# A change to a kernel

A Trainium2 kernel in raw Bass. Each change is traced through the code before it is run; then its result is given, and at the end why.

## The inputs

The reference program's inputs, by name, type and shape:

~~~text
dense_ctx: float32 [1024, 16]
ids: int32 [1024, 32]
tbl_0: float32 [1000, 64]
tbl_1: float32 [125000, 64]
tbl_2: float32 [1000, 64]
tbl_3: float32 [1250, 64]
tbl_4: float32 [1000, 64]
tbl_5: float32 [125000, 64]
tbl_6: float32 [1250, 64]
tbl_7: float32 [1000, 64]
tbl_8: float32 [1250, 64]
tbl_9: float32 [1000, 64]
tbl_10: float32 [12500, 64]
tbl_11: float32 [1000, 64]
tbl_12: float32 [12500, 64]
tbl_13: float32 [1250, 64]
tbl_14: float32 [1250, 64]
tbl_15: float32 [1250, 64]
tbl_16: float32 [12500, 64]
tbl_17: float32 [125000, 64]
tbl_18: float32 [1000, 64]
tbl_19: float32 [1250, 64]
tbl_20: float32 [1000, 64]
tbl_21: float32 [12500, 64]
tbl_22: float32 [1000, 64]
tbl_23: float32 [1000, 64]
tbl_24: float32 [12500, 64]
tbl_25: float32 [1000, 64]
tbl_26: float32 [12500, 64]
tbl_27: float32 [1000, 64]
tbl_28: float32 [1250, 64]
tbl_29: float32 [12500, 64]
tbl_30: float32 [1000, 64]
tbl_31: float32 [1000, 64]
W_top1: float32 [512, 512]
b_top1: float32 [512]
W_top2: float32 [512, 256]
b_top2: float32 [256]
W_top3: float32 [256, 1]
L0_rec_kernel: float32 [64, 496, 64]
~~~

## The kernel

This version passes the check below.

~~~python
import concourse.bass as bass
from concourse import mybir
from contextlib import ExitStack
BATCH, FIELDS, EMBED, CTX = 1024, 32, 64, 16
H1, H2 = 512, 256
P = 128
BT = BATCH // P
HALVES = 2
HB = BATCH // HALVES
FIRST = [0] * (FIELDS + 1)
for _c in range(1, FIELDS):
    FIRST[_c + 1] = FIRST[_c] + (_c + 1) // 2
TILES = FIRST[FIELDS]
BANK_TILES = P // 2
BANKS = TILES // BANK_TILES
GROUP = 4
FIELD_OF = [c for c in range(1, FIELDS) for _ in range((c + 1) // 2)]
SPARE = [c for c in range(1, FIELDS, 2)]
CHUNK = 8
CHUNKS = TILES // CHUNK
K_SLOTS, RAW_SLOTS = 4, 2
ROW_SLOTS = 3
MOV_SLOTS = 2
PSUM_SLOTS = 2
PROD_SLOTS = 8
PAIR_AHEAD, SPLIT_AHEAD = 7, 5
GATHER_BOUND = 12
def pair_at(c):
    if c <= GATHER_BOUND:
        return FIRST[c] - 1
    return max(FIRST[c] - PAIR_AHEAD, FIRST[c - 1] + 1) - 1
def split_at(c):
    if c <= GATHER_BOUND:
        return FIRST[c] - 1
    return max(FIRST[c] - SPLIT_AHEAD, FIRST[c - 1] + 1) - 1
def lo_at(c):
    return min(split_at(c) + 1, FIRST[c] - 1)
def chunk_at(k):
    return -1 if k < K_SLOTS else CHUNK * (k - K_SLOTS + 1) + 1
def pairs_until(c):
    return c // 2 + 1
def build(nc, ids, tables, kmat, ctx_t, w1, b1, w2, b2, w3, out):
    f32, f32r, i32 = mybir.dt.float32, mybir.dt.float32r, mybir.dt.int32
    ALU, ACT = mybir.AluOpType, mybir.ActivationFunctionType
    ctx = ExitStack()
    with ctx:
        def sb(name, shape, dt=f32):
            return ctx.enter_context(nc.sbuf_tensor(name, shape, dt))
        def sem(name):
            return ctx.enter_context(nc.semaphore(name))
        idx = sb("idx", [P, BT * FIELDS], i32)
        rows = sb("rows", [P, ROW_SLOTS, BT, 2, EMBED])
        twice = sb("twice", [P, MOV_SLOTS, BT, 2, EMBED])
        k_raw = sb("k_raw", [P, RAW_SLOTS, CHUNK * P])
        k_split = sb("k_split", [P, K_SLOTS, CHUNK * P], f32r)
        mov_hi = sb("mov_hi", [P, MOV_SLOTS, BATCH], f32r)
        mov_lo = sb("mov_lo", [P, MOV_SLOTS, BATCH], f32r)
        pairs = sb("pairs", [P, FIELDS // 2, BATCH])
        prod = sb("prod", [P, PROD_SLOTS, BATCH])
        z = sb("z", [P, BANKS, BATCH])
        ctx_rows = sb("ctx_rows", [P, BANKS, BATCH])
        ident = sb("ident", [P, P])
        pick = sb("pick", [P, 62])
        w1_sb = sb("w1_sb", [P, BANKS, H1])
        w2_sb = sb("w2_sb", [P, H1 // P, H2])
        w3_sb = sb("w3_sb", [P, H2 // P])
        b1_sb = sb("b1_sb", [P, H1 // P])
        b2_sb = sb("b2_sb", [P, H2 // P])
        y_sb = sb("y_sb", [1, BATCH])
        h1 = prod[:, 0:4, :]
        h2 = prod[:, 4:6, :]
        psum = ctx.enter_context(nc.psum_tensor("psum", [P, 8, HB], f32))
        tile_ps = [psum[:, 2 * s:2 * s + 2, :] for s in range(PSUM_SLOTS)]
        turn_ps = psum[:, 4:6, :].rearrange("p h b -> p (h b)")
        z_ps = psum[:, 6:8, :]
        idx_loaded = sem("idx_loaded")
        rows_loaded = [sem(f"rows_loaded{s}") for s in range(2 * ROW_SLOTS)]
        raw_loaded = [sem(f"raw_loaded{s}") for s in range(RAW_SLOTS)]
        weights_loaded = sem("weights_loaded")
        ctx_zeroed = sem("ctx_zeroed")
        ctx_loaded = sem("ctx_loaded")
        ident_blank = sem("ident_blank")
        pick_blank = sem("pick_blank")
        consts_set = sem("consts_set")
        k_hi_done = sem("k_hi_done")
        k_lo_done = sem("k_lo_done")
        doubled = sem("doubled")
        pair_turned = sem("pair_turned")
        field_turned = sem("field_turned")
        pair_done = sem("pair_done")
        mov_hi_done = sem("mov_hi_done")
        mov_lo_done = sem("mov_lo_done")
        tile_done = sem("tile_done")
        prod_done = sem("prod_done")
        summed = sem("summed")
        z_done = sem("z_done")
        h1_ps_done = sem("h1_ps_done")
        h1_done = sem("h1_done")
        h2_ps_done = sem("h2_ps_done")
        h2_done = sem("h2_done")
        y_ps_done = sem("y_ps_done")
        y_done = sem("y_done")
        stored = sem("stored")
        block = ctx.enter_context(nc.Block())
        @block.sync
        def _(sp):
            sp.dma_start(idx[:, :], ids).then_inc(idx_loaded, 16)
            for k in range(CHUNKS):
                if k >= RAW_SLOTS:
                    sp.wait_ge(k_lo_done, k - RAW_SLOTS + 1)
                for half in range(2):
                    sp.dma_start(k_raw[64 * half:64 * half + 64, k % RAW_SLOTS, :],
                                 kmat[:, k * CHUNK * P:(k + 1) * CHUNK * P]).then_inc(raw_loaded[k % RAW_SLOTS], 16)
                if k == 3:
                    for dst, src in ((w1_sb[:, :, :], w1.rearrange("(k p) f -> p k f", p=P)),
                                     (w2_sb[:, :, :], w2.rearrange("(k p) f -> p k f", p=P)),
                                     (w3_sb[:, :], w3), (b1_sb[:, :], b1), (b2_sb[:, :], b2)):
                        sp.dma_start(dst, src).then_inc(weights_loaded, 16)
                    sp.wait_ge(ctx_zeroed, 1)
                    for n, c in enumerate(SPARE):
                        tile = FIRST[c + 1] - 1
                        row = 32 * (tile % GROUP) + 2 * (tile % BANK_TILES // GROUP) + 1
                        sp.dma_start(ctx_rows[row:row + 1, tile // BANK_TILES, :],
                                     ctx_t[n:n + 1, :]).then_inc(ctx_loaded, 16)
            sp.wait_ge(y_done, HALVES)
            sp.dma_start(out.rearrange("b one -> one b"), y_sb[:, :]).then_inc(stored, 16)
            sp.wait_ge(stored, 16)
        @block.gpsimd
        def _(pool):
            nc.gpsimd.memset(ident[:, :], 0.0).then_inc(ident_blank, 1)
            pool.wait_ge(ident_blank, 1)
            nc.gpsimd.affine_select(out=ident[:, :], in_=ident[:, :], compare_op=ALU.not_equal, fill=1.0, base=0,
                                    pattern=[[-1, P]], channel_multiplier=1).then_inc(consts_set, 1)
            pool.wait_ge(idx_loaded, 16)
            for f in range(FIELDS):
                if f >= 2 * ROW_SLOTS:
                    before = f - 2 * ROW_SLOTS
                    pool.wait_ge(pair_turned, pairs_until(before))
                    if before:
                        pool.wait_ge(doubled, before)
                for t in range(BT):
                    nc.gpsimd.indirect_dma_start(
                        out=rows[:, f // 2 % ROW_SLOTS, t, f % 2, :], out_offset=None, in_=tables[f],
                        in_offset=bass.IndirectOffsetOnAxis(ap=idx[:, f * BT + t:f * BT + t + 1], axis=0),
                    ).then_inc(rows_loaded[f % (2 * ROW_SLOTS)], 16)
        @block.tensor
        def _(pe):
            def transpose_pair(c):
                for f in (c - 1, c):
                    pe.wait_ge(rows_loaded[f % (2 * ROW_SLOTS)], 16 * BT * (f // (2 * ROW_SLOTS) + 1))
                if c > 1:
                    pe.wait_ge(mov_lo_done, c - 1)
                for t in range(BT):
                    two_fields = rows[:, c // 2 % ROW_SLOTS, t, :, :].rearrange("p f j -> p (f j)")
                    last = nc.tensor.transpose(turn_ps[:, t * P:(t + 1) * P], two_fields, ident[:, :])
                last.then_inc(pair_turned, 1)
            def transpose_field(c):
                pe.wait_ge(doubled, c)
                if c % 2:
                    pe.wait_ge(pair_done, pairs_until(c))
                else:
                    pe.wait_ge(mov_lo_done, c - 1)
                for t in range(BT):
                    same_field = twice[:, c % MOV_SLOTS, t, :, :].rearrange("p f j -> p (f j)")
                    last = nc.tensor.transpose(turn_ps[:, t * P:(t + 1) * P], same_field, ident[:, :])
                last.then_inc(field_turned, 1)
            def prepare(after):
                for c in range(1, FIELDS):
                    if c % 2 and pair_at(c) == after:
                        transpose_pair(c)
                    if split_at(c) == after:
                        transpose_field(c)
            def sum_group(group, half):
                bank_first = group % (BANK_TILES // GROUP) == 0
                if bank_first:
                    pe.wait_ge(z_done, HALVES * (group // (BANK_TILES // GROUP)))
                t = group % (BANK_TILES // GROUP)
                pe.wait_ge(prod_done, GROUP * (group + 1))
                for g in range(GROUP):
                    last = nc.tensor.matmul(z_ps[32 * g:32 * g + 32, half, :], pick[:, 30 - 2 * t:62 - 2 * t],
                                            prod[:, (GROUP * group + g) % PROD_SLOTS, half * HB:(half + 1) * HB],
                                            start=bank_first, stop=t == BANK_TILES // GROUP - 1)
                last.then_inc(summed, 1)
            pe.wait_ge(consts_set, 3)
            prepare(-1)
            for n in range(TILES):
                c = FIELD_OF[n]
                if n == FIRST[c]:
                    pe.wait_ge(mov_lo_done, c)
                if n % CHUNK == 0:
                    pe.wait_ge(k_lo_done, n // CHUNK + 1)
                if n >= PSUM_SLOTS:
                    pe.wait_ge(prod_done, n - PSUM_SLOTS + 1)
                k_tile = k_split[:, n // CHUNK % K_SLOTS, n % CHUNK * P:(n % CHUNK + 1) * P]
                for half in range(HALVES):
                    b = slice(half * HB, (half + 1) * HB)
                    nc.tensor.matmul(tile_ps[n % PSUM_SLOTS][:, half, :], k_tile, mov_hi[:, c % MOV_SLOTS, b],
                                     start=True, stop=False)
                    last = nc.tensor.matmul(tile_ps[n % PSUM_SLOTS][:, half, :], k_tile, mov_lo[:, c % MOV_SLOTS, b],
                                            start=False, stop=True)
                last.then_inc(tile_done, 1)
                if n % GROUP in (1, 3) and n >= GROUP:
                    sum_group(n // GROUP - 1, n % GROUP // 2)
                prepare(n)
            for half in range(HALVES):
                sum_group(TILES // GROUP - 1, half)
            pe.wait_ge(weights_loaded, 5 * 16)
            pe.wait_ge(z_done, HALVES * BANKS)
            pe.wait_ge(prod_done, TILES)
            for half in range(HALVES):
                b = slice(half * HB, (half + 1) * HB)
                for m in range(H1 // P):
                    for k in range(BANKS):
                        last = nc.tensor.matmul(psum[:, 4 * half + m, :], w1_sb[:, k, m * P:(m + 1) * P], z[:, k, b],
                                                start=k == 0, stop=k == BANKS - 1)
                    last.then_inc(h1_ps_done, 1)
            for half in range(HALVES):
                b = slice(half * HB, (half + 1) * HB)
                pe.wait_ge(h1_done, H1 // P * (half + 1))
                for m in range(H2 // P):
                    for k in range(H1 // P):
                        last = nc.tensor.matmul(psum[:, 4 * half + m, :], w2_sb[:, k, m * P:(m + 1) * P], h1[:, k, b],
                                                start=k == 0, stop=k == H1 // P - 1)
                    last.then_inc(h2_ps_done, 1)
            for half in range(HALVES):
                b = slice(half * HB, (half + 1) * HB)
                pe.wait_ge(h2_done, H2 // P * (half + 1))
                for k in range(H2 // P):
                    last = nc.tensor.matmul(psum[0:1, 4 * half + 2, :], w3_sb[:, k:k + 1], h2[:, k, b],
                                            start=k == 0, stop=k == H2 // P - 1)
                last.then_inc(y_ps_done, 1)
        @block.scalar
        def _(act):
            def round_chunk(k):
                act.wait_ge(raw_loaded[k % RAW_SLOTS], 32 * (k // RAW_SLOTS + 1))
                if k >= K_SLOTS:
                    act.wait_ge(tile_done, CHUNK * (k - K_SLOTS + 1))
                nc.scalar.copy(k_split[:, k % K_SLOTS, :], k_raw[:, k % RAW_SLOTS, :]).then_inc(k_hi_done, 1)
            def double_field(c):
                act.wait_ge(rows_loaded[c % (2 * ROW_SLOTS)], 16 * BT * (c // (2 * ROW_SLOTS) + 1))
                if c > MOV_SLOTS:
                    act.wait_ge(field_turned, c - MOV_SLOTS)
                field = rows[:, c // 2 % ROW_SLOTS, :, c % 2, :]
                nc.scalar.copy(twice[:, c % MOV_SLOTS, :, :, :],
                               field.unsqueeze(2).broadcast_to([P, BT, 2, EMBED])).then_inc(doubled, 1)
            def keep_pair(c):
                act.wait_ge(pair_turned, pairs_until(c))
                nc.scalar.copy(pairs[:, c // 2, :], turn_ps).then_inc(pair_done, 1)
            def round_field(c):
                act.wait_ge(field_turned, c)
                if c > MOV_SLOTS:
                    act.wait_ge(tile_done, FIRST[c - MOV_SLOTS + 1])
                nc.scalar.copy(mov_hi[:, c % MOV_SLOTS, :], turn_ps).then_inc(mov_hi_done, 1)
            for n in range(-1, TILES):
                for k in range(CHUNKS):
                    if chunk_at(k) - 2 == n or (n == -1 and chunk_at(k) == -1):
                        round_chunk(k)
                for c in range(1, FIELDS):
                    if pair_at(c) == n:
                        double_field(c)
                    if c % 2 and pair_at(c) == n:
                        keep_pair(c)
                    if split_at(c) == n:
                        round_field(c)
            for half in range(HALVES):
                b = slice(half * HB, (half + 1) * HB)
                for m in range(H1 // P):
                    act.wait_ge(h1_ps_done, H1 // P * half + m + 1)
                    nc.scalar.activation(h1[:, m, b], psum[:, 4 * half + m, :], ACT.Relu,
                                         bias=b1_sb[:, m:m + 1]).then_inc(h1_done, 1)
            for half in range(HALVES):
                b = slice(half * HB, (half + 1) * HB)
                for m in range(H2 // P):
                    act.wait_ge(h2_ps_done, H2 // P * half + m + 1)
                    nc.scalar.activation(h2[:, m, b], psum[:, 4 * half + m, :], ACT.Relu,
                                         bias=b2_sb[:, m:m + 1]).then_inc(h2_done, 1)
            for half in range(HALVES):
                act.wait_ge(y_ps_done, half + 1)
                nc.scalar.copy(y_sb[:, half * HB:(half + 1) * HB], psum[0:1, 4 * half + 2, :]).then_inc(y_done, 1)
        @block.vector
        def _(dve):
            def finish_chunk(k):
                dve.wait_ge(k_hi_done, k + 1)
                lo = k_split[64:128, k % K_SLOTS, :]
                nc.vector.tensor_tensor(lo, k_raw[64:128, k % RAW_SLOTS, :], lo.bitcast(f32),
                                        ALU.subtract).then_inc(k_lo_done, 1)
            def finish_field(c):
                dve.wait_ge(mov_hi_done, c)
                nc.vector.tensor_tensor(mov_lo[:, c % MOV_SLOTS, :], turn_ps, mov_hi[:, c % MOV_SLOTS, :].bitcast(f32),
                                        ALU.subtract).then_inc(mov_lo_done, 1)
            def read_bank(bank):
                groups = HALVES * BANK_TILES // GROUP * (bank + 1)
                for half in range(HALVES):
                    b = slice(half * HB, (half + 1) * HB)
                    dve.wait_ge(summed, groups - 1 + half)
                    nc.vector.tensor_tensor(z[:, bank, b], z_ps[:, half, :], ctx_rows[:, bank, b],
                                            ALU.add).then_inc(z_done, 1)
            nc.vector.memset(pick[:, :], 0.0).then_inc(pick_blank, 1)
            dve.wait_ge(pick_blank, 1)
            nc.vector.memset(pick[0:64, 30:31], 1.0).then_inc(consts_set, 1)
            nc.vector.memset(pick[64:128, 31:32], 1.0).then_inc(consts_set, 1)
            nc.vector.memset(ctx_rows[:, :, :], 0.0).then_inc(ctx_zeroed, 1)
            for n in range(-1, TILES):
                if n >= 0:
                    c = FIELD_OF[n]
                    k = n - FIRST[c]
                    dve.wait_ge(tile_done, n + 1)
                    if n == FIRST[c] and c % 2:
                        dve.wait_ge(pair_done, pairs_until(c))
                    if n >= PROD_SLOTS:
                        dve.wait_ge(summed, HALVES * ((n - PROD_SLOTS) // GROUP + 1))
                    nc.vector.tensor_tensor(prod[:, n % PROD_SLOTS, :],
                                            tile_ps[n % PSUM_SLOTS].rearrange("p h b -> p (h b)"), pairs[:, k, :],
                                            ALU.mult).then_inc(prod_done, 1)
                for k in range(CHUNKS):
                    if chunk_at(k) == n:
                        finish_chunk(k)
                for c in range(1, FIELDS):
                    if lo_at(c) == n:
                        finish_field(c)
                if n % BANK_TILES == GROUP - 1 and n > GROUP:
                    if n < 2 * BANK_TILES:
                        dve.wait_ge(ctx_loaded, 16 * len(SPARE))
                    read_bank(n // BANK_TILES - 1)
            read_bank(BANKS - 1)
def kernel(ids, dense_ctx, W_top1, b_top1, W_top2, b_top2, W_top3, L0_rec_kernel, **tables):
    import numpy as np
    import concourse.bacc as bacc
    from concourse.bass_utils import run_bass_kernel_spmd
    slots, spare = [], []
    for c in range(1, FIELDS):
        for r in range(c + c % 2):
            if r < c:
                slots.append(r * FIELDS - r * (r + 1) // 2 + c - r - 1)
            else:
                spare.append(len(slots))
                slots.append(-1)
    kept = np.array([s for s, p in enumerate(slots) if p >= 0])
    pair = np.array([p for p in slots if p >= 0])
    K = np.asarray(L0_rec_kernel)
    kmat = np.zeros((EMBED, len(slots), EMBED), K.dtype)
    kmat[:, kept] = K[:, pair]
    tile = np.arange(len(slots)) // 2
    place = P * (tile // BANK_TILES) + 32 * (tile % GROUP) + 2 * (tile % BANK_TILES // GROUP) + np.arange(len(slots)) % 2
    W1 = np.asarray(W_top1)
    w1 = np.zeros_like(W1)
    w1[place[kept]] = W1[pair]
    w1[place[np.array(spare)]] = W1[len(pair):]
    arrays = {
        "ids": np.ascontiguousarray(np.asarray(ids).reshape(BT, P, FIELDS).transpose(1, 2, 0).reshape(P, FIELDS * BT)),
        "kmat": kmat.reshape(EMBED, -1),
        "ctx_t": np.ascontiguousarray(np.asarray(dense_ctx).T),
        "w1": w1,
        "b1": np.ascontiguousarray(np.asarray(b_top1).reshape(-1, P).T),
        "w2": np.ascontiguousarray(np.asarray(W_top2)),
        "b2": np.ascontiguousarray(np.asarray(b_top2).reshape(-1, P).T),
        "w3": np.ascontiguousarray(np.asarray(W_top3).reshape(-1, P).T),
    }
    for f in range(FIELDS):
        arrays[f"tbl_{f}"] = np.ascontiguousarray(np.asarray(tables[f"tbl_{f}"]))
    nc = bacc.Bacc("TRN2", target_bir_lowering=False, num_devices=1)
    ap = {name: nc.dram_tensor(f"{name}_dram", a.shape, mybir.dt.from_np(a.dtype), kind="ExternalInput").ap()
          for name, a in arrays.items()}
    out = nc.dram_tensor("y_dram", (BATCH, 1), mybir.dt.float32, kind="ExternalOutput").ap()
    build(nc, ap["ids"], [ap[f"tbl_{f}"] for f in range(FIELDS)], ap["kmat"], ap["ctx_t"],
          ap["w1"], ap["b1"], ap["w2"], ap["b2"], ap["w3"], out)
    result = run_bass_kernel_spmd(nc, [{f"{name}_dram": a for name, a in arrays.items()}], core_ids=[0])
    return result.results[0]["y_dram"]
~~~

## The check

Each version is built for the chip and then run in the instruction-level simulator with its race detector on. The run must end, and the outputs must be finite and agree with the reference within bounds. A version can fail by a data race, a semaphore race, a deadlock, NaN or inf, wrong values, a read of memory that it has not written, or a refusal by the build. The simulator fills memory that was never written with NaN and refuses most reads of bytes that still belong to an earlier tile.

## Change 1, to the kernel above

~~~diff
--- before.py
+++ after.py
@@ -14,31 +14,85 @@
 BANK_TILES = P // 2
 BANKS = TILES // BANK_TILES
 GROUP = 4
-FIELD_OF = [c for c in range(1, FIELDS) for _ in range((c + 1) // 2)]
+BANK_GROUPS = BANK_TILES // 4
+GROUP = 4
+GROUPS = TILES // GROUP
 SPARE = [c for c in range(1, FIELDS, 2)]
+HT = BT // HALVES
+C0 = 20
 CHUNK = 8
 CHUNKS = TILES // CHUNK
-K_SLOTS, RAW_SLOTS = 4, 2
+K_SLOTS = -(-FIRST[C0] // CHUNK)
+RAW_SLOTS = 2
 ROW_SLOTS = 3
 MOV_SLOTS = 2
-PSUM_SLOTS = 2
+PSUM_SLOTS = 3
 PROD_SLOTS = 8
-PAIR_AHEAD, SPLIT_AHEAD = 7, 5
-GATHER_BOUND = 12
-def pair_at(c):
-    if c <= GATHER_BOUND:
-        return FIRST[c] - 1
-    return max(FIRST[c] - PAIR_AHEAD, FIRST[c - 1] + 1) - 1
-def split_at(c):
-    if c <= GATHER_BOUND:
-        return FIRST[c] - 1
-    return max(FIRST[c] - SPLIT_AHEAD, FIRST[c - 1] + 1) - 1
-def lo_at(c):
-    return min(split_at(c) + 1, FIRST[c] - 1)
-def chunk_at(k):
-    return -1 if k < K_SLOTS else CHUNK * (k - K_SLOTS + 1) + 1
-def pairs_until(c):
-    return c // 2 + 1
+STEPS = ([(c, (0,)) for c in range(1, C0)] + [(c, (1,)) for c in range(1, C0)]
+         + [(c, (0, 1)) for c in range(C0, FIELDS)])
+LOADS = ([(f, (0,)) for f in range(C0)] + [(f, (1,)) for f in range(C0)]
+         + [(f, (0, 1)) for f in range(C0, FIELDS)])
+LOAD_OF = [LOADS.index(step) for step in STEPS]
+UNITS = [(s, n) for s, (c, _) in enumerate(STEPS) for n in range(FIRST[c], FIRST[c + 1])]
+UNIT_OF = {(n, h): u for u, (s, n) in enumerate(UNITS) for h in STEPS[s][1]}
+FIRST_UNIT = [next(u for u, (s, _) in enumerate(UNITS) if s == step) for step in range(len(STEPS))] + [len(UNITS)]
+CHUNK_FIRST = [min(u for u, (_, n) in enumerate(UNITS) if n // CHUNK == k) for k in range(CHUNKS)]
+CHUNK_LAST = [max(u for u, (_, n) in enumerate(UNITS) if n // CHUNK == k) for k in range(CHUNKS)]
+def plan():
+    after = [[] for _ in range(len(UNITS) + 8)]
+    def put(u, *step):
+        after[max(u, 0)].append(step)
+    for s, (c, halves) in enumerate(STEPS):
+        first, before = FIRST_UNIT[s], FIRST_UNIT[max(s - 1, 0)] + 1
+        waits_for_gather = len(halves) == 1 and c <= (PACED[halves[0]])
+        pair_lead, field_lead, lo_lead = (0, 0, 0) if waits_for_gather else LEAD[len(halves)]
+        at = max(first - pair_lead, min(before, first))
+        put(at, "double", s)
+        if c % 2:
+            put(at, "pair", s)
+        at = max(first - field_lead, min(before, first))
+        put(at, "field", s)
+        put(max(first - lo_lead, at), "lo", s)
+    for k in range(CHUNKS):
+        at = CHUNK_FIRST[k] - CHUNK_LEAD
+        if k >= K_SLOTS:
+            at = max(at, CHUNK_LAST[k - K_SLOTS] + 2)
+        put(at, "round", k)
+        put(max(at + 2, 0) if at > 0 else 0, "finish", k)
+    for g in range(GROUPS):
+        for h in range(HALVES):
+            u = UNIT_OF[GROUP * g + GROUP - 1, h]
+            both = len(STEPS[UNITS[u][0]][1]) == 2
+            u += 3 if h == 0 or not both else 5
+            put(min(u, len(UNITS)), "sum", g, h)
+            if g % BANK_GROUPS == BANK_GROUPS - 1:
+                put(min(u, len(UNITS)), "read", g // BANK_GROUPS, h)
+    order = []
+    for u in range(len(after)):
+        order += after[u]
+        if u < len(UNITS):
+            order.append(("tile", u))
+    return order
+PACED = (14, 14)
+LEAD = {1: (12, 9, 8), 2: (8, 6, 5)}
+CHUNK_LEAD = 20
+ORDER = plan()
+NUMBER = {}
+for _step in ORDER:
+    NUMBER[_step] = sum(1 for k in NUMBER if k[0] == _step[0]) + 1
+PSUM_USES = [step for step in ORDER if step[0] in ("tile", "pair", "field")]
+PSUM_SLOT = {step: n % PSUM_SLOTS for n, step in enumerate(PSUM_USES)}
+CTX_TILES = [FIRST[c + 1] - 1 for c in SPARE]
+assert [k[1] for k in ORDER if k[0] == "field"] == list(range(len(STEPS)))
+assert [k[1] for k in ORDER if k[0] == "finish"] == list(range(CHUNKS))
+def pairs_until(load):
+    return load // 2 + 1
+def steps_until(load):
+    return sum(1 for n in LOAD_OF if n <= load)
+def rows_count(load):
+    return 16 * HT * sum(len(LOADS[n][1]) for n in range(load % (2 * ROW_SLOTS), load + 1, 2 * ROW_SLOTS))
+def spans(halves):
+    return slice(halves[0] * HB, (halves[-1] + 1) * HB)
 def build(nc, ids, tables, kmat, ctx_t, w1, b1, w2, b2, w3, out):
     f32, f32r, i32 = mybir.dt.float32, mybir.dt.float32r, mybir.dt.int32
     ALU, ACT = mybir.AluOpType, mybir.ActivationFunctionType
@@ -50,7 +104,7 @@
             return ctx.enter_context(nc.semaphore(name))
         idx = sb("idx", [P, BT * FIELDS], i32)
         rows = sb("rows", [P, ROW_SLOTS, BT, 2, EMBED])
-        twice = sb("twice", [P, MOV_SLOTS, BT, 2, EMBED])
+        twice = sb("twice", [P, BT, 2, EMBED])
         k_raw = sb("k_raw", [P, RAW_SLOTS, CHUNK * P])
         k_split = sb("k_split", [P, K_SLOTS, CHUNK * P], f32r)
         mov_hi = sb("mov_hi", [P, MOV_SLOTS, BATCH], f32r)
@@ -58,27 +112,30 @@
         pairs = sb("pairs", [P, FIELDS // 2, BATCH])
         prod = sb("prod", [P, PROD_SLOTS, BATCH])
         z = sb("z", [P, BANKS, BATCH])
-        ctx_rows = sb("ctx_rows", [P, BANKS, BATCH])
         ident = sb("ident", [P, P])
         pick = sb("pick", [P, 62])
-        w1_sb = sb("w1_sb", [P, BANKS, H1])
-        w2_sb = sb("w2_sb", [P, H1 // P, H2])
         w3_sb = sb("w3_sb", [P, H2 // P])
         b1_sb = sb("b1_sb", [P, H1 // P])
         b2_sb = sb("b2_sb", [P, H2 // P])
-        y_sb = sb("y_sb", [1, BATCH])
+        w1_sb = k_raw[:, :, :].rearrange("p s (k f) -> p (s k) f", f=H1)
+        w2_sb = rows[:, :, :, :, :].rearrange("p s t f j -> p (s t f j)")[:, 0:H1 // P * H2].rearrange(
+            "p (k f) -> p k f", f=H2)
         h1 = prod[:, 0:4, :]
         h2 = prod[:, 4:6, :]
+        y_sb = prod[0:1, 6, :]
         psum = ctx.enter_context(nc.psum_tensor("psum", [P, 8, HB], f32))
-        tile_ps = [psum[:, 2 * s:2 * s + 2, :] for s in range(PSUM_SLOTS)]
-        turn_ps = psum[:, 4:6, :].rearrange("p h b -> p (h b)")
-        z_ps = psum[:, 6:8, :]
+        z_ps = psum[:, 2 * PSUM_SLOTS:2 * PSUM_SLOTS + HALVES, :]
+        def slot(step, width):
+            s = 2 * PSUM_SLOT[step]
+            return psum[:, s:s + 2, :].rearrange("p h b -> p (h b)")[:, 0:width]
         idx_loaded = sem("idx_loaded")
         rows_loaded = [sem(f"rows_loaded{s}") for s in range(2 * ROW_SLOTS)]
         raw_loaded = [sem(f"raw_loaded{s}") for s in range(RAW_SLOTS)]
-        weights_loaded = sem("weights_loaded")
-        ctx_zeroed = sem("ctx_zeroed")
+        small_loaded = sem("small_loaded")
+        w1_loaded = sem("w1_loaded")
+        w2_loaded = sem("w2_loaded")
         ctx_loaded = sem("ctx_loaded")
+        last_ctx_loaded = sem("last_ctx_loaded")
         ident_blank = sem("ident_blank")
         pick_blank = sem("pick_blank")
         consts_set = sem("consts_set")
@@ -104,129 +161,159 @@
         block = ctx.enter_context(nc.Block())
         @block.sync
         def _(sp):
-            sp.dma_start(idx[:, :], ids).then_inc(idx_loaded, 16)
-            for k in range(CHUNKS):
-                if k >= RAW_SLOTS:
-                    sp.wait_ge(k_lo_done, k - RAW_SLOTS + 1)
+            def load_chunk(k):
                 for half in range(2):
                     sp.dma_start(k_raw[64 * half:64 * half + 64, k % RAW_SLOTS, :],
                                  kmat[:, k * CHUNK * P:(k + 1) * CHUNK * P]).then_inc(raw_loaded[k % RAW_SLOTS], 16)
-                if k == 3:
-                    for dst, src in ((w1_sb[:, :, :], w1.rearrange("(k p) f -> p k f", p=P)),
-                                     (w2_sb[:, :, :], w2.rearrange("(k p) f -> p k f", p=P)),
-                                     (w3_sb[:, :], w3), (b1_sb[:, :], b1), (b2_sb[:, :], b2)):
-                        sp.dma_start(dst, src).then_inc(weights_loaded, 16)
-                    sp.wait_ge(ctx_zeroed, 1)
-                    for n, c in enumerate(SPARE):
-                        tile = FIRST[c + 1] - 1
-                        row = 32 * (tile % GROUP) + 2 * (tile % BANK_TILES // GROUP) + 1
-                        sp.dma_start(ctx_rows[row:row + 1, tile // BANK_TILES, :],
-                                     ctx_t[n:n + 1, :]).then_inc(ctx_loaded, 16)
+            sp.dma_start(idx[:, :], ids).then_inc(idx_loaded, 16)
+            for k in range(RAW_SLOTS):
+                load_chunk(k)
+            for dst, src in ((w3_sb[:, :], w3), (b1_sb[:, :], b1), (b2_sb[:, :], b2)):
+                sp.dma_start(dst, src).then_inc(small_loaded, 16)
+            for step in ORDER:
+                if step[0] == "finish" and step[1] + RAW_SLOTS < CHUNKS:
+                    sp.wait_ge(k_lo_done, step[1] + 1)
+                    load_chunk(step[1] + RAW_SLOTS)
+                if step[0] == "read":
+                    bank, h = step[1:]
+                    sp.wait_ge(z_done, NUMBER[step])
+                    for n, tile in enumerate(CTX_TILES):
+                        if tile // BANK_TILES == bank:
+                            row = 32 * (tile % GROUP) + 2 * (tile % BANK_TILES // GROUP) + 1
+                            sp.dma_start(z[row:row + 1, bank, spans((h,))], ctx_t[n:n + 1, spans((h,))]).then_inc(
+                                last_ctx_loaded if bank == BANKS - 1 else ctx_loaded, 16)
+                    if bank == BANKS - 2 and h == HALVES - 1:
+                        sp.wait_ge(pair_turned, pairs_until(len(LOADS) - 1))
+                        sp.wait_ge(doubled, len(STEPS))
+                        sp.dma_start(w2_sb, w2.rearrange("(k p) f -> p k f", p=P)).then_inc(w2_loaded, 16)
+                if step == ("finish", CHUNKS - 1):
+                    sp.wait_ge(k_lo_done, CHUNKS)
+                    sp.dma_start(w1_sb, w1.rearrange("(k p) f -> p k f", p=P)).then_inc(w1_loaded, 16)
             sp.wait_ge(y_done, HALVES)
-            sp.dma_start(out.rearrange("b one -> one b"), y_sb[:, :]).then_inc(stored, 16)
+            sp.dma_start(out.rearrange("b one -> one b"), y_sb).then_inc(stored, 16)
             sp.wait_ge(stored, 16)
         @block.gpsimd
         def _(pool):
+            def gather(load):
+                f, halves = LOADS[load]
+                before = load - 2 * ROW_SLOTS
+                if before >= 0:
+                    pool.wait_ge(pair_turned, pairs_until(before))
+                    if steps_until(before):
+                        pool.wait_ge(doubled, steps_until(before))
+                for h in halves:
+                    for t in range(h * HT, (h + 1) * HT):
+                        nc.gpsimd.indirect_dma_start(
+                            out=rows[:, load // 2 % ROW_SLOTS, t, load % 2, :], out_offset=None, in_=tables[f],
+                            in_offset=bass.IndirectOffsetOnAxis(ap=idx[:, f * BT + t:f * BT + t + 1], axis=0),
+                        ).then_inc(rows_loaded[load % (2 * ROW_SLOTS)], 16)
+            pool.wait_ge(idx_loaded, 16)
+            gather(0)
+            gather(1)
             nc.gpsimd.memset(ident[:, :], 0.0).then_inc(ident_blank, 1)
             pool.wait_ge(ident_blank, 1)
             nc.gpsimd.affine_select(out=ident[:, :], in_=ident[:, :], compare_op=ALU.not_equal, fill=1.0, base=0,
                                     pattern=[[-1, P]], channel_multiplier=1).then_inc(consts_set, 1)
-            pool.wait_ge(idx_loaded, 16)
-            for f in range(FIELDS):
-                if f >= 2 * ROW_SLOTS:
-                    before = f - 2 * ROW_SLOTS
-                    pool.wait_ge(pair_turned, pairs_until(before))
-                    if before:
-                        pool.wait_ge(doubled, before)
-                for t in range(BT):
-                    nc.gpsimd.indirect_dma_start(
-                        out=rows[:, f // 2 % ROW_SLOTS, t, f % 2, :], out_offset=None, in_=tables[f],
-                        in_offset=bass.IndirectOffsetOnAxis(ap=idx[:, f * BT + t:f * BT + t + 1], axis=0),
-                    ).then_inc(rows_loaded[f % (2 * ROW_SLOTS)], 16)
+            for load in range(2, 2 * ROW_SLOTS):
+                gather(load)
+            for step in ORDER:
+                if step[0] == "field":
+                    load = LOAD_OF[step[1]]
+                    for n in ((load - 1, load) if load % 2 else ()):
+                        if n + 2 * ROW_SLOTS < len(LOADS):
+                            gather(n + 2 * ROW_SLOTS)
         @block.tensor
         def _(pe):
-            def transpose_pair(c):
-                for f in (c - 1, c):
-                    pe.wait_ge(rows_loaded[f % (2 * ROW_SLOTS)], 16 * BT * (f // (2 * ROW_SLOTS) + 1))
-                if c > 1:
-                    pe.wait_ge(mov_lo_done, c - 1)
-                for t in range(BT):
-                    two_fields = rows[:, c // 2 % ROW_SLOTS, t, :, :].rearrange("p f j -> p (f j)")
-                    last = nc.tensor.transpose(turn_ps[:, t * P:(t + 1) * P], two_fields, ident[:, :])
+            def wait_slot(step):
+                n = PSUM_USES.index(step) - PSUM_SLOTS
+                if n >= 0:
+                    done = {"tile": prod_done, "pair": pair_done, "field": mov_lo_done}[PSUM_USES[n][0]]
+                    pe.wait_ge(done, NUMBER[PSUM_USES[n]])
+            def transpose_pair(step):
+                load, halves = LOAD_OF[step[1]], STEPS[step[1]][1]
+                for n in (load - 1, load):
+                    pe.wait_ge(rows_loaded[n % (2 * ROW_SLOTS)], rows_count(n))
+                wait_slot(step)
+                for n, t in enumerate(range(halves[0] * HT, (halves[-1] + 1) * HT)):
+                    two_fields = rows[:, load // 2 % ROW_SLOTS, t, :, :].rearrange("p f j -> p (f j)")
+                    last = nc.tensor.transpose(slot(step, BATCH)[:, n * P:(n + 1) * P], two_fields, ident[:, :])
                 last.then_inc(pair_turned, 1)
-            def transpose_field(c):
-                pe.wait_ge(doubled, c)
-                if c % 2:
-                    pe.wait_ge(pair_done, pairs_until(c))
-                else:
-                    pe.wait_ge(mov_lo_done, c - 1)
-                for t in range(BT):
-                    same_field = twice[:, c % MOV_SLOTS, t, :, :].rearrange("p f j -> p (f j)")
-                    last = nc.tensor.transpose(turn_ps[:, t * P:(t + 1) * P], same_field, ident[:, :])
+            def transpose_field(step):
+                pe.wait_ge(doubled, step[1] + 1)
+                wait_slot(step)
+                for n in range(HT * len(STEPS[step[1]][1])):
+                    same_field = twice[:, n, :, :].rearrange("p f j -> p (f j)")
+                    last = nc.tensor.transpose(slot(step, BATCH)[:, n * P:(n + 1) * P], same_field, ident[:, :])
                 last.then_inc(field_turned, 1)
-            def prepare(after):
-                for c in range(1, FIELDS):
-                    if c % 2 and pair_at(c) == after:
-                        transpose_pair(c)
-                    if split_at(c) == after:
-                        transpose_field(c)
-            def sum_group(group, half):
-                bank_first = group % (BANK_TILES // GROUP) == 0
-                if bank_first:
-                    pe.wait_ge(z_done, HALVES * (group // (BANK_TILES // GROUP)))
-                t = group % (BANK_TILES // GROUP)
-                pe.wait_ge(prod_done, GROUP * (group + 1))
-                for g in range(GROUP):
-                    last = nc.tensor.matmul(z_ps[32 * g:32 * g + 32, half, :], pick[:, 30 - 2 * t:62 - 2 * t],
-                                            prod[:, (GROUP * group + g) % PROD_SLOTS, half * HB:(half + 1) * HB],
-                                            start=bank_first, stop=t == BANK_TILES // GROUP - 1)
+            def make_tile(step):
+                u = step[1]
+                s, tile = UNITS[u]
+                halves = STEPS[s][1]
+                if u == FIRST_UNIT[s]:
+                    pe.wait_ge(mov_lo_done, s + 1)
+                if u == CHUNK_FIRST[tile // CHUNK]:
+                    pe.wait_ge(k_lo_done, tile // CHUNK + 1)
+                wait_slot(step)
+                k_tile = k_split[:, tile // CHUNK % K_SLOTS, tile % CHUNK * P:(tile % CHUNK + 1) * P]
+                for n in range(len(halves)):
+                    b = slice(n * HB, (n + 1) * HB)
+                    nc.tensor.matmul(slot(step, BATCH)[:, b], k_tile, mov_hi[:, s % MOV_SLOTS, b],
+                                     start=True, stop=False)
+                    last = nc.tensor.matmul(slot(step, BATCH)[:, b], k_tile, mov_lo[:, s % MOV_SLOTS, b],
+                                            start=False, stop=True)
+                last.then_inc(tile_done, 1)
+            def sum_group(step):
+                group, h = step[1:]
+                t = group % BANK_GROUPS
+                if t == 0 and group:
+                    pe.wait_ge(z_done, NUMBER["read", group // BANK_GROUPS - 1, h])
+                units = [UNIT_OF[GROUP * group + g, h] for g in range(GROUP)]
+                pe.wait_ge(prod_done, units[-1] + 1)
+                for g, u in enumerate(units):
+                    n = STEPS[UNITS[u][0]][1].index(h)
+                    last = nc.tensor.matmul(z_ps[32 * g:32 * g + 32, h, :], pick[:, 30 - 2 * t:62 - 2 * t],
+                                            prod[:, u % PROD_SLOTS, n * HB:(n + 1) * HB],
+                                            start=t == 0, stop=t == BANK_GROUPS - 1)
                 last.then_inc(summed, 1)
             pe.wait_ge(consts_set, 3)
-            prepare(-1)
-            for n in range(TILES):
-                c = FIELD_OF[n]
-                if n == FIRST[c]:
-                    pe.wait_ge(mov_lo_done, c)
-                if n % CHUNK == 0:
-                    pe.wait_ge(k_lo_done, n // CHUNK + 1)
-                if n >= PSUM_SLOTS:
-                    pe.wait_ge(prod_done, n - PSUM_SLOTS + 1)
-                k_tile = k_split[:, n // CHUNK % K_SLOTS, n % CHUNK * P:(n % CHUNK + 1) * P]
-                for half in range(HALVES):
-                    b = slice(half * HB, (half + 1) * HB)
-                    nc.tensor.matmul(tile_ps[n % PSUM_SLOTS][:, half, :], k_tile, mov_hi[:, c % MOV_SLOTS, b],
-                                     start=True, stop=False)
-                    last = nc.tensor.matmul(tile_ps[n % PSUM_SLOTS][:, half, :], k_tile, mov_lo[:, c % MOV_SLOTS, b],
-                                            start=False, stop=True)
-                last.then_inc(tile_done, 1)
-                if n % GROUP in (1, 3) and n >= GROUP:
-                    sum_group(n // GROUP - 1, n % GROUP // 2)
-                prepare(n)
+            for step in ORDER:
+                if step[0] == "pair":
+                    transpose_pair(step)
+                if step[0] == "field":
+                    transpose_field(step)
+                if step[0] == "tile":
+                    make_tile(step)
+                if step[0] == "sum":
+                    sum_group(step)
+            def layer1(half, m, k):
+                return nc.tensor.matmul(psum[:, 4 * half + m, :], w1_sb[:, k, m * P:(m + 1) * P],
+                                        z[:, k, spans((half,))], start=k == 0, stop=k == BANKS - 1)
+            pe.wait_ge(w1_loaded, 16)
+            pe.wait_ge(prod_done, len(UNITS))
+            pe.wait_ge(ctx_loaded, 16 * HALVES * sum(t // BANK_TILES < BANKS - 1 for t in CTX_TILES))
+            for m in range(H1 // P):
+                for k in range(BANKS - 1):
+                    layer1(0, m, k)
+            pe.wait_ge(last_ctx_loaded, 16 * HALVES * sum(t // BANK_TILES == BANKS - 1 for t in CTX_TILES))
+            for m in range(H1 // P):
+                layer1(0, m, BANKS - 1).then_inc(h1_ps_done, 1)
+            for m in range(H1 // P):
+                for k in range(BANKS):
+                    last = layer1(1, m, k)
+                last.then_inc(h1_ps_done, 1)
+            pe.wait_ge(w2_loaded, 16)
+            pe.wait_ge(small_loaded, 3 * 16)
             for half in range(HALVES):
-                sum_group(TILES // GROUP - 1, half)
-            pe.wait_ge(weights_loaded, 5 * 16)
-            pe.wait_ge(z_done, HALVES * BANKS)
-            pe.wait_ge(prod_done, TILES)
-            for half in range(HALVES):
-                b = slice(half * HB, (half + 1) * HB)
-                for m in range(H1 // P):
-                    for k in range(BANKS):
-                        last = nc.tensor.matmul(psum[:, 4 * half + m, :], w1_sb[:, k, m * P:(m + 1) * P], z[:, k, b],
-                                                start=k == 0, stop=k == BANKS - 1)
-                    last.then_inc(h1_ps_done, 1)
-            for half in range(HALVES):
-                b = slice(half * HB, (half + 1) * HB)
                 pe.wait_ge(h1_done, H1 // P * (half + 1))
                 for m in range(H2 // P):
                     for k in range(H1 // P):
-                        last = nc.tensor.matmul(psum[:, 4 * half + m, :], w2_sb[:, k, m * P:(m + 1) * P], h1[:, k, b],
-                                                start=k == 0, stop=k == H1 // P - 1)
+                        last = nc.tensor.matmul(psum[:, 4 * half + m, :], w2_sb[:, k, m * P:(m + 1) * P],
+                                                h1[:, k, spans((half,))], start=k == 0, stop=k == H1 // P - 1)
                     last.then_inc(h2_ps_done, 1)
             for half in range(HALVES):
-                b = slice(half * HB, (half + 1) * HB)
                 pe.wait_ge(h2_done, H2 // P * (half + 1))
                 for k in range(H2 // P):
-                    last = nc.tensor.matmul(psum[0:1, 4 * half + 2, :], w3_sb[:, k:k + 1], h2[:, k, b],
+                    last = nc.tensor.matmul(psum[0:1, 4 * half + 2, :], w3_sb[:, k:k + 1], h2[:, k, spans((half,))],
                                             start=k == 0, stop=k == H2 // P - 1)
                 last.then_inc(y_ps_done, 1)
         @block.scalar
@@ -234,49 +321,57 @@
             def round_chunk(k):
                 act.wait_ge(raw_loaded[k % RAW_SLOTS], 32 * (k // RAW_SLOTS + 1))
                 if k >= K_SLOTS:
-                    act.wait_ge(tile_done, CHUNK * (k - K_SLOTS + 1))
+                    act.wait_ge(tile_done, CHUNK_LAST[k - K_SLOTS] + 1)
                 nc.scalar.copy(k_split[:, k % K_SLOTS, :], k_raw[:, k % RAW_SLOTS, :]).then_inc(k_hi_done, 1)
-            def double_field(c):
-                act.wait_ge(rows_loaded[c % (2 * ROW_SLOTS)], 16 * BT * (c // (2 * ROW_SLOTS) + 1))
-                if c > MOV_SLOTS:
-                    act.wait_ge(field_turned, c - MOV_SLOTS)
-                field = rows[:, c // 2 % ROW_SLOTS, :, c % 2, :]
-                nc.scalar.copy(twice[:, c % MOV_SLOTS, :, :, :],
-                               field.unsqueeze(2).broadcast_to([P, BT, 2, EMBED])).then_inc(doubled, 1)
-            def keep_pair(c):
-                act.wait_ge(pair_turned, pairs_until(c))
-                nc.scalar.copy(pairs[:, c // 2, :], turn_ps).then_inc(pair_done, 1)
-            def round_field(c):
-                act.wait_ge(field_turned, c)
-                if c > MOV_SLOTS:
-                    act.wait_ge(tile_done, FIRST[c - MOV_SLOTS + 1])
-                nc.scalar.copy(mov_hi[:, c % MOV_SLOTS, :], turn_ps).then_inc(mov_hi_done, 1)
-            for n in range(-1, TILES):
-                for k in range(CHUNKS):
-                    if chunk_at(k) - 2 == n or (n == -1 and chunk_at(k) == -1):
-                        round_chunk(k)
-                for c in range(1, FIELDS):
-                    if pair_at(c) == n:
-                        double_field(c)
-                    if c % 2 and pair_at(c) == n:
-                        keep_pair(c)
-                    if split_at(c) == n:
-                        round_field(c)
+            def double_field(s):
+                load, halves = LOAD_OF[s], STEPS[s][1]
+                act.wait_ge(rows_loaded[load % (2 * ROW_SLOTS)], rows_count(load))
+                if s:
+                    act.wait_ge(field_turned, s)
+                tiles = HT * len(halves)
+                field = rows[:, load // 2 % ROW_SLOTS, halves[0] * HT:(halves[-1] + 1) * HT, load % 2, :]
+                nc.scalar.copy(twice[:, 0:tiles, :, :],
+                               field.unsqueeze(2).broadcast_to([P, tiles, 2, EMBED])).then_inc(doubled, 1)
+            def keep_pair(step):
+                c, halves = STEPS[step[1]]
+                act.wait_ge(pair_turned, NUMBER[step])
+                nc.scalar.copy(pairs[:, c // 2, spans(halves)], slot(step, HB * len(halves))).then_inc(pair_done, 1)
+            def round_field(step):
+                s = step[1]
+                act.wait_ge(field_turned, s + 1)
+                if s >= MOV_SLOTS:
+                    act.wait_ge(tile_done, FIRST_UNIT[s - MOV_SLOTS + 1])
+                width = HB * len(STEPS[s][1])
+                nc.scalar.copy(mov_hi[:, s % MOV_SLOTS, 0:width], slot(step, width)).then_inc(mov_hi_done, 1)
+            def read_bank(step):
+                bank, h = step[1:]
+                act.wait_ge(summed, NUMBER["sum", BANK_GROUPS * (bank + 1) - 1, h])
+                nc.scalar.copy(z[:, bank, spans((h,))], z_ps[:, h, :]).then_inc(z_done, 1)
+            for step in ORDER:
+                if step[0] == "round":
+                    round_chunk(step[1])
+                if step[0] == "double":
+                    double_field(step[1])
+                if step[0] == "pair":
+                    keep_pair(step)
+                if step[0] == "field":
+                    round_field(step)
+                if step[0] == "read":
+                    read_bank(step)
+            act.wait_ge(small_loaded, 3 * 16)
             for half in range(HALVES):
-                b = slice(half * HB, (half + 1) * HB)
                 for m in range(H1 // P):
                     act.wait_ge(h1_ps_done, H1 // P * half + m + 1)
-                    nc.scalar.activation(h1[:, m, b], psum[:, 4 * half + m, :], ACT.Relu,
+                    nc.scalar.activation(h1[:, m, spans((half,))], psum[:, 4 * half + m, :], ACT.Relu,
                                          bias=b1_sb[:, m:m + 1]).then_inc(h1_done, 1)
             for half in range(HALVES):
-                b = slice(half * HB, (half + 1) * HB)
                 for m in range(H2 // P):
                     act.wait_ge(h2_ps_done, H2 // P * half + m + 1)
-                    nc.scalar.activation(h2[:, m, b], psum[:, 4 * half + m, :], ACT.Relu,
+                    nc.scalar.activation(h2[:, m, spans((half,))], psum[:, 4 * half + m, :], ACT.Relu,
                                          bias=b2_sb[:, m:m + 1]).then_inc(h2_done, 1)
             for half in range(HALVES):
                 act.wait_ge(y_ps_done, half + 1)
-                nc.scalar.copy(y_sb[:, half * HB:(half + 1) * HB], psum[0:1, 4 * half + 2, :]).then_inc(y_done, 1)
+                nc.scalar.copy(y_sb[:, spans((half,))], psum[0:1, 4 * half + 2, :]).then_inc(y_done, 1)
         @block.vector
         def _(dve):
             def finish_chunk(k):
@@ -284,45 +379,36 @@
                 lo = k_split[64:128, k % K_SLOTS, :]
                 nc.vector.tensor_tensor(lo, k_raw[64:128, k % RAW_SLOTS, :], lo.bitcast(f32),
                                         ALU.subtract).then_inc(k_lo_done, 1)
-            def finish_field(c):
-                dve.wait_ge(mov_hi_done, c)
-                nc.vector.tensor_tensor(mov_lo[:, c % MOV_SLOTS, :], turn_ps, mov_hi[:, c % MOV_SLOTS, :].bitcast(f32),
+            def finish_field(s):
+                dve.wait_ge(mov_hi_done, s + 1)
+                width = HB * len(STEPS[s][1])
+                hi = mov_hi[:, s % MOV_SLOTS, 0:width].bitcast(f32)
+                nc.vector.tensor_tensor(mov_lo[:, s % MOV_SLOTS, 0:width], slot(("field", s), width), hi,
                                         ALU.subtract).then_inc(mov_lo_done, 1)
-            def read_bank(bank):
-                groups = HALVES * BANK_TILES // GROUP * (bank + 1)
-                for half in range(HALVES):
-                    b = slice(half * HB, (half + 1) * HB)
-                    dve.wait_ge(summed, groups - 1 + half)
-                    nc.vector.tensor_tensor(z[:, bank, b], z_ps[:, half, :], ctx_rows[:, bank, b],
-                                            ALU.add).then_inc(z_done, 1)
+            def multiply(step):
+                u = step[1]
+                s, tile = UNITS[u]
+                c, halves = STEPS[s]
+                dve.wait_ge(tile_done, u + 1)
+                if u == FIRST_UNIT[s] and c % 2:
+                    dve.wait_ge(pair_done, NUMBER["pair", s])
+                if u >= PROD_SLOTS:
+                    old_step, old_tile = UNITS[u - PROD_SLOTS]
+                    dve.wait_ge(summed, NUMBER["sum", old_tile // GROUP, STEPS[old_step][1][-1]])
+                width = HB * len(halves)
+                nc.vector.tensor_tensor(prod[:, u % PROD_SLOTS, 0:width], slot(step, width),
+                                        pairs[:, tile - FIRST[c], spans(halves)], ALU.mult).then_inc(prod_done, 1)
             nc.vector.memset(pick[:, :], 0.0).then_inc(pick_blank, 1)
             dve.wait_ge(pick_blank, 1)
             nc.vector.memset(pick[0:64, 30:31], 1.0).then_inc(consts_set, 1)
             nc.vector.memset(pick[64:128, 31:32], 1.0).then_inc(consts_set, 1)
-            nc.vector.memset(ctx_rows[:, :, :], 0.0).then_inc(ctx_zeroed, 1)
-            for n in range(-1, TILES):
-                if n >= 0:
-                    c = FIELD_OF[n]
-                    k = n - FIRST[c]
-                    dve.wait_ge(tile_done, n + 1)
-                    if n == FIRST[c] and c % 2:
-                        dve.wait_ge(pair_done, pairs_until(c))
-                    if n >= PROD_SLOTS:
-                        dve.wait_ge(summed, HALVES * ((n - PROD_SLOTS) // GROUP + 1))
-                    nc.vector.tensor_tensor(prod[:, n % PROD_SLOTS, :],
-                                            tile_ps[n % PSUM_SLOTS].rearrange("p h b -> p (h b)"), pairs[:, k, :],
-                                            ALU.mult).then_inc(prod_done, 1)
-                for k in range(CHUNKS):
-                    if chunk_at(k) == n:
-                        finish_chunk(k)
-                for c in range(1, FIELDS):
-                    if lo_at(c) == n:
-                        finish_field(c)
-                if n % BANK_TILES == GROUP - 1 and n > GROUP:
-                    if n < 2 * BANK_TILES:
-                        dve.wait_ge(ctx_loaded, 16 * len(SPARE))
-                    read_bank(n // BANK_TILES - 1)
-            read_bank(BANKS - 1)
+            for step in ORDER:
+                if step[0] == "finish":
+                    finish_chunk(step[1])
+                if step[0] == "lo":
+                    finish_field(step[1])
+                if step[0] == "tile":
+                    multiply(step)
 def kernel(ids, dense_ctx, W_top1, b_top1, W_top2, b_top2, W_top3, L0_rec_kernel, **tables):
     import numpy as np
     import concourse.bacc as bacc
~~~

### Trace

**Step 1. Hunks in order.**
- Constants: `FIELD_OF`, `pair_at` and similar go. `STEPS`, `LOADS`, `UNITS` and `plan()` arrive, with `K_SLOTS = -(-FIRST[C0] // CHUNK)` and `PSUM_SLOTS = 3`.
- Buffers: `twice` becomes single; `ctx_rows`, `w1_sb`, `w2_sb` and `y_sb` lose their own space. `w1_sb` aliases `k_raw`, `w2_sb` aliases `rows`, `y_sb` aliases `prod`. `z_ps` stays at banks 6 and 7; slots take banks 0 to 5.
- Semaphores: `small_loaded`, `w1_loaded`, `w2_loaded`, `last_ctx_loaded` are new; `weights_loaded`, `ctx_zeroed` go.
- Sync queue: chunk loads, context rows and weights are issued while walking `ORDER`.
- Pool: gathers by load, at `field` steps. Tensor: walks `ORDER`, with `wait_slot`; layer 1 is split.
- Scalar: takes over `read_bank`. Vector: `multiply`, `finish_field`, `finish_chunk` by `ORDER`.

**Step 2. Numbers.** `FIRST` runs 0, 1, 2, 4, 6, 9, ...; FIRST[20]=100, FIRST[27]=182, FIRST[28]=196, FIRST[29]=210, FIRST[30]=225, FIRST[31]=240, TILES=256. So K_SLOTS=13, CHUNKS=32, BANKS=4, BANK_GROUPS=16. There are 19+19+12=50 steps and 100+100+156=356 units. A tile n≥100 is unit n+100. Loads are 20+20+12=52.

**Step 3. Does SBUF hold it?** Bytes per partition: k_split 53248, rows 12288, twice 4096, k_raw 8192, mov_hi and mov_lo 16384, pairs 65536, prod 32768, z 16384, idx 1024, ident 512, pick 248, small weights 32. The sum is 210712. The Trainium skill's SBUF page gives 224 KiB less 16 KiB of descriptor scratch, that is about 208 KiB. About 2,100 bytes remain, so it fits.

**Step 4. Views.** `k_raw` holds 2×1024 = 4×512 values, which is `w1_sb`. `rows` holds 3072, of which `w2_sb` takes 4×256. Both are float32, as are their sources.

**Step 5. Gathers.** C0 is even, so `load % 2` equals `c % 2`. Load 6 waits `pair_turned` ≥ 1 and, since `steps_until(0)` is 0, nothing on `doubled`. Load 7 waits `doubled` ≥ 1. Load 26 reuses load 20's place: `pair_turned` ≥ 11, and 11 is the pair of loads 20 and 21. `rows_count` sums all loads of one semaphore. Its next increment comes only after the pair turned and the fields doubled, so no wait can be met by a later load's partial counts.

**Step 6. Do the PSUM slots cycle?** `wait_slot` takes the use three places back and waits for its reader: `prod_done`, `pair_done` or `mov_lo_done`. A field's `lo` sits at most one unit after its `field`: leads are (9, 8) or (6, 5). At that distance only one tile lies between, so the third following use comes after `lo`. Slots alternate in whole bank pairs, so no bank is shared by two live uses.

**Step 7. Is a `prod` slot freed in order?** Unit u waits for the sum of unit u-8's group. That group's last unit is at most u-5, and the latest sum position is last unit plus 5, which is u. Steps in `after[u]` precede tile u. The tensor queue therefore issues that sum before tile u, and `dve.wait_ge(summed, ...)` can be met.

**Step 8. Early chunks.** Rounds 0, 1 and 2 all fall at 0, but each `put(at, "round", k)` is followed by its `finish`. Finish 0 therefore releases chunk 2's load before round 2 needs it. From k=3 on, the round is at CHUNK_FIRST-20 and the finish is two units later. `CHUNK_LAST[k-13]+2` stays below that: for k=13 it is 109 against 184.

**Step 9. Bank reads and context rows.** `sp.wait_ge(z_done, NUMBER[step])` puts the row DMA behind the scalar copy that fills the same rows of `z`. At the first read, tile 63 half 0, unit 63 plus 3 is 66. Scalar reaches it without anything that sync issues later. This closes for ordinary reads. The queue is in order, though, and one read carries more waits.

**Step 10. The w2 load.** Under `if bank == BANKS - 2 and h == HALVES - 1` sync executes:
`sp.wait_ge(pair_turned, pairs_until(len(LOADS) - 1))`, which is 26, and `sp.wait_ge(doubled, len(STEPS))`, which is 50.
Where is read (2, 1)? Group 47 ends at tile 191, unit 291, c=27, both halves. With h=1 the offset is 5, so it stands at 296.

Where is the fiftieth `double`? Step 49 is c=31, first unit 340. The lead is 8 and `before` is 325+1=326, so it stands at max(332, 326)=332, with pair 26 beside it. Sync therefore stops at 296 until scalar has gone through 332.

**Step 11. Can scalar reach 332 with sync stopped at 296?** Chunk k in this region first serves unit 8k+100; its round is at 8k+80 and its finish at 8k+82.
- Finish 26 is at 290: sync has issued chunk 28.
- Finish 27 is at 298, after the stop: `load_chunk(29)` has not been issued.
- Round 28 is at 304: served.
- Round 29 is at 312: scalar executes `act.wait_ge(raw_loaded[k % RAW_SLOTS], 32 * (k // RAW_SLOTS + 1))`, which is `raw_loaded[1]` ≥ 32×15=480.

Slot 1's loads are chunks 1, 3, ..., 27, fourteen of them, for 448. The missing 32 come only from chunk 29, behind the stop. By 312 scalar has done `double` for step 47 (c=29, at 302). Step 48 (c=30) is at max(317, 311)=317. So `doubled` stays at 48 and never reaches 50.

The cycle: sync waits for scalar's `doubled`; scalar's next instruction waits for sync's chunk 29. No other queue loads `k_raw` or increments `doubled`. Tensor's pair 26 also needs scalar's progress, since chunk 29's `k_lo_done` gates unit 332 onward and field 48 waits on `doubled`. The hang holds on every schedule, because each queue follows `ORDER` strictly.

**Step 12. Remaining places, briefly.** Does the tail of layer 1 overwrite `z_ps`? Half 1 uses banks 4 to 7 after `last_ctx_loaded` at its full count, which follows both copies of bank 3. `w1_sb` waits `k_lo_done` ≥ 32, after all readers of `k_raw`. `h1` over `prod` is written after layer 1, which follows the queue's last sums. `twice` is protected by `act.wait_ge(field_turned, s)`. `mov_hi` is protected by `tile_done` up to `FIRST_UNIT[s - 1]`. Nothing there fails earlier than unit 312.

**Step 13. Weighing.** Memory, slots and counts close up to about unit 296. The w2 load asks for the last field's doubling from inside a sync queue that must still feed three chunks. Scalar cannot double that field without chunk 29. The forecast is a deadlock, certain on any schedule, with no fault seen ahead of it.

Verdict before the run: it deadlocks (chance of passing: 3 in 100).

### Result

The version deadlocked.

~~~text
DeadlockException: Deadlock detected!
simulate(): machine quiescent with 38 timeline(s) still parked — deadlock:
  core 0 I-174: parked on SemWait { wait: SyncWait { sync_type: semaphore, id: 120, ant_name: Some("pair_turned"), wait_mode: sem_ge_imm, wait_value: Some(26), wait_reg: None }, receive_overhead_ns: 0 }
  core 0 I-3386: parked on SemWait { wait: SyncWait { sync_type: semaphore, id: 126, ant_name: Some("prod_done"), wait_mode: sem_ge_imm, wait_value: Some(315), wait_reg: None }, receive_overhead_ns: 29 }
  core 0 I-4213: parked on SemWait { wait: SyncWait { sync_type: semaphore, id: 108, ant_name: Some("raw_loaded1"), wait_mode: sem_ge_imm, wait_value: Some(480), wait_reg: None }, receive_overhead_ns: 4 }
  core 0 I-5388: parked on SemWait { wait: SyncWait { sync_type: semaphore, id: 117, ant_name: Some("k_hi_done"), wait_mode: sem_ge_imm, wait_value: Some(30), wait_reg: None }, receive_overhead_ns: 7 }
~~~

## Trying a fix

Steps 10 and 11 found it. The message's `pair_turned` 26 is sync's first w2 wait, `raw_loaded1` 480 scalar's wait for chunk 29, and `k_hi_done` 30 vector's `finish_chunk(29)`. The w2 load must follow every chunk load; the w1 block at `finish` 31 supplies that.

~~~diff
--- before.py
+++ after.py
@@ -183,11 +183,10 @@
                             sp.dma_start(z[row:row + 1, bank, spans((h,))], ctx_t[n:n + 1, spans((h,))]).then_inc(
                                 last_ctx_loaded if bank == BANKS - 1 else ctx_loaded, 16)
-                    if bank == BANKS - 2 and h == HALVES - 1:
-                        sp.wait_ge(pair_turned, pairs_until(len(LOADS) - 1))
-                        sp.wait_ge(doubled, len(STEPS))
-                        sp.dma_start(w2_sb, w2.rearrange("(k p) f -> p k f", p=P)).then_inc(w2_loaded, 16)
                 if step == ("finish", CHUNKS - 1):
                     sp.wait_ge(k_lo_done, CHUNKS)
                     sp.dma_start(w1_sb, w1.rearrange("(k p) f -> p k f", p=P)).then_inc(w1_loaded, 16)
+                    sp.wait_ge(pair_turned, pairs_until(len(LOADS) - 1))
+                    sp.wait_ge(doubled, len(STEPS))
+                    sp.dma_start(w2_sb, w2.rearrange("(k p) f -> p k f", p=P)).then_inc(w2_loaded, 16)
             sp.wait_ge(y_done, HALVES)
             sp.dma_start(out.rearrange("b one -> one b"), y_sb).then_inc(stored, 16)
~~~

At `finish` 31, position 330, all 32 chunks have been issued, so scalar and tensor can reach the last `double` and `pair` at 332 without sync. The bank 3 reads come at 356, after the moved waits can be met. Both waits still guard `rows`, and tensor still waits for `w2_loaded`. No byte or count changes. The remaining risk is a fault in the tail, such as an aliased buffer or the context counts, that the hang hid; recounting shows none. Chance of passing: 89 in 100.

The patched version passed the check.

The run confirms that the hang is gone and that no second fault shows; it was not run on a chip. The patch cures: both waits and the load stay, behind the last chunk load. "The w2 load must follow every chunk load" is too strong. `w2_sb` covers only row slot 0, last used by loads 48 and 49, so waits for `pair_turned` 25 and `doubled` 48, both planned at 302, could have stayed at the old place.

## Why change 1 failed

The rule comes from the code's queue order: a wait in an in-order queue may not need progress that depends on an instruction behind it. The earlier kernel gave `w2_sb` its own space, so its load needed neither wait. A chip would likely hang too: the Trainium skill's overview gives each engine its own instruction stream, and its page on debugging hangs names unsatisfiable semaphore waits as a cause; not run.

The trace in hindsight. Steps 10 and 11 decided it.

Step 11 errs twice. "sync waits for scalar's `doubled`": sync is parked on the earlier wait, `pair_turned` 26, which tensor must raise. "since chunk 29's `k_lo_done` gates unit 332 onward": `plan()` puts pair 26 in `after[332]`, ahead of tile 332, so that gate does not hold it. Tensor is held by `prod_done` 315, through vector's wait for `k_hi_done` 30.

To carry over. When a load is made to reuse a buffer and is placed in an in-order issuing queue, compare the position where its waits can be met with the instructions behind it in that queue that the waited-for engines need first.
